# A change to a kernel

A Trainium2 kernel in Tile. Each change is traced through the code before it is run; then its result is given, and at the end why.

## The inputs

The reference program's inputs, by name, type and shape:

~~~text
x: float32 [1, 64, 64, 96]
L0_conv_in_proj_w: float32 [96, 384]
L0_conv_conv_w: float32 [192, 1, 3, 3]
L0_conv_conv_b: float32 [192]
L0_conv_x_proj_w: float32 [192, 38]
L0_conv_dt_proj_w: float32 [6, 192]
L0_conv_dt_proj_b: float32 [192]
L0_conv_A_log: float32 [192, 16]
L0_conv_D_skip: float32 [192]
L0_conv_out_proj_w: float32 [192, 96]
L0_conv_ln_g: float32 [192]
L0_conv_ln_b: float32 [192]
L1_conv_in_proj_w: float32 [384, 96]
L1_conv_conv_w: float32 [192, 1, 3, 3]
L1_conv_conv_b: float32 [192]
L1_conv_x_proj_weight: float32 [4, 38, 192]
L1_conv_dt_projs_weight: float32 [4, 192, 6]
L1_conv_dt_projs_bias: float32 [4, 192]
L1_conv_A_logs: float32 [4, 192, 16]
L1_conv_Ds: float32 [4, 192]
L1_conv_ln_gamma: float32 [192]
L1_conv_ln_beta: float32 [192]
L1_conv_out_proj_w: float32 [96, 192]
~~~

## The kernel

This version passes the check below. Parts that the changes do not touch are left out, as marked.

~~~python
from contextlib import ExitStack
from functools import partial
import concourse.bass as bass
import concourse.tile as tile
from concourse import mybir
from concourse._compat import with_exitstack
from concourse.masks import make_identity
F32 = mybir.dt.float32
BF16 = mybir.dt.bfloat16
AF = mybir.ActivationFunctionType
ALU = mybir.AluOpType
AX = mybir.AxisListType
PSUM = bass.MemoryType.PSUM
DRAM = bass.MemoryType.DRAM
HW = 64
L = HW * HW
DM = 96
DI = 192
# ... lines 19 to 21 left out
TC = 1024
HT = TC // 2
NCH = L // TC
SR = HT // HW
# ... lines 26 to 31 left out
V_CW, V_CB, V_G, V_B, V_D = 0, 9, 10, 11, 12
NV = 16
HALF = (slice(0, 64), slice(64, 128))
# ... lines 35 to 47 left out
):
    nc = tc.nc
    const = ctx.enter_context(tc.tile_pool(name="const", bufs=1))
    pers = ctx.enter_context(tc.tile_pool(name="pers", bufs=1))
    wts = ctx.enter_context(tc.tile_pool(name="wts", bufs=1))
    swp = ctx.enter_context(tc.tile_pool(name="swp", bufs=1))
    dpool = ctx.enter_context(tc.tile_pool(name="dpool", bufs=1, space=DRAM))
# ... lines 55 to 59 left out
    ident = const.tile([128, 128], F32, name="ident")
# ... lines 61 to 63 left out
    for half in HALF:
        nc.vector.memset(pos[half, half], 1.0 / DI)
    fold = const.tile([128, 128], F32, name="fold")
    for half in HALF:
# ... lines 68 to 74 left out
        for half in HALF:
# ... lines 76 to 83 left out
    eps5 = const.tile([128, 1], F32, name="eps5")
    nc.vector.memset(eps5, 1e-5)
    gav = const.tile([DM, DM], F32, name="gav")
# ... lines 87 to 105 left out
    szd = [dpool.tile([3, 128, L // 2], F32, name=f"szd{l}") for l in range(2)]
    xp = ExitStack()
    xT = xp.enter_context(tc.tile_pool(name="xT0", bufs=1)).tile([DM, L], F32, name="xT0")
    st = [pers.tile([DM, 8, 6], F32, name=f"st{l}") for l in range(2)]
    with tc.tile_pool(name="ld", bufs=8) as ld, tc.tile_pool(
        name="ldp", bufs=4, space=PSUM
    ) as ldp:
        xr = x.rearrange("(g p j) c -> g p j c", p=128, j=4)
# ... lines 114 to 182 left out
        for h, half in enumerate(HALF):
# ... lines 184 to 187 left out
    def both(dst, src, queue=nc.sync):
        for half in HALF:
# ... lines 190 to 197 left out
    pe, act, dve, pool, sp = (
        Ordered(e) for e in (nc.tensor, nc.scalar, nc.vector, nc.gpsimd, nc.sync)
    )
    def near_scans(weights):
        xw, dwb = (v[0] for v in weights[:2])
        WN = 4 * NEAR
        with ExitStack() as sc:
            once = sc.enter_context(tc.tile_pool(name="near", bufs=1, reuse_waits="tile"))
            nb = sc.enter_context(tc.tile_pool(name="nearb", bufs=2, reuse_waits="tile"))
            pps = sc.enter_context(tc.tile_pool(name="nearp", bufs=1, space=PSUM, reuse_waits="tile"))
# ... lines 208 to 340 left out
            B, cb, at = [], [], 0
# ... lines 342 to 424 left out
            def add(j):
# ... lines 426 to 434 left out
                for n, m, s in states(j):
                    w = min(n, HW)
                    of = hc[:, s].rearrange("p (s k w) -> p k s w", s=4, w=w)
# ... lines 438 to 448 left out
            def sum_up(T):
# ... lines 450 to 456 left out
                for h, half in enumerate(HALF):
                    for d, cols in enumerate((slice(0, k), slice(HW - k, HW))):
                        of = along(d, ps[half, 2 + d].rearrange("p k w -> p w k")).rearrange(
                            "p w k -> p k w"
                        )
                        of = along(d, of).rearrange("p k (c h r) -> p k c h r", c=NCH, h=2)
# ... lines 463 to 499 left out
    def far_scans(weights):
        xw, dwb, (am, *_) = (v[0] for v in weights)
        with ExitStack() as sc:
            pre = sc.enter_context(tc.tile_pool(name="fpre", bufs=1))
            mn = sc.enter_context(tc.tile_pool(name="fmn", bufs=2))
            pps = sc.enter_context(tc.tile_pool(name="fps", bufs=1, space=PSUM))
# ... lines 506 to 512 left out
            def chunk(k, p, d, c):
# ... lines 514 to 551 left out
                for T in range(3):
# ... lines 553 to 578 left out
                    for m in range(NP):
# ... lines 580 to 584 left out
                        B = pps.tile([128, TC], F32, tag="B", name=f"fB{k}_{T}_{m}")
# ... lines 586 to 603 left out
                    for h, half in enumerate(HALF):
                        if p == 0:
                            to, of = y[T][half, HT * c : HT * (c + 1)], yp[half, halves[h]]
                        else:
                            to = columns(y[T][half], h, slice(cols * c, cols * (c + 1)))
                            of = of_columns(yp[half], h)
# ... lines 610 to 612 left out
    def scans(weights, pps, ready):
        xw, dwb, _ = weights
# ... lines 615 to 620 left out
        pe, act, dve, pool, sp = (
            Ordered(e) for e in (nc.tensor, nc.scalar, nc.vector, nc.gpsimd, nc.sync)
        )
        with ExitStack() as sc:
            pre = sc.enter_context(tc.tile_pool(name="pre", bufs=1, reuse_waits="tile"))
            mn = sc.enter_context(tc.tile_pool(name="mn", bufs=3, reuse_waits="tile"))
            dram = sc.enter_context(tc.tile_pool(name="dram", bufs=3, space=DRAM))
# ... lines 628 to 630 left out
            halves = [slice(0, HT), slice(HT, TC)]
            state = [{} for _ in GROUPS]
# ... lines 633 to 635 left out
            room = [(nm, [128, HT], F32, 1) for nm in ("w", "ln")]
            room += [("turn", [128, HT // 2], F32, 1)]
            room += [(f"{nm}{T}", [128, HT], F32, 1) for nm in ("sp", "su") for T in range(3)]
            room += [("BT", [128, 8, NS], F32, 2)]
            room += [(f"duT{e}", [128, 2, 3, 64], F32, 1) for e in range(4)]
            room += [("B3", [NB, TC], BF16, 3)]
            for tag, shape, kind, bufs in room:
                pre.tile(shape, kind, tag=tag, name=f"{tag}room", bufs=bufs)
# ... lines 644 to 647 left out
            def views(t, c):
                k = SR // 2
                v = t.rearrange("p (r two w) -> p r two w", two=2, w=HW)[:, k * c : k * (c + 1)]
                def part(o):
                    return lambda s: s.rearrange("p (r two w) -> p r two w", two=2, w=HW)[:, :, o, :]
# ... lines 653 to 655 left out
            def prelude(k):
# ... lines 657 to 659 left out
                def turn(T):
                    t = pre.tile([128, HT // 2], F32, tag="turn", name=f"turn{k}_{T}")
                    v = views(u[T], c)[1][0]
                    t3 = t.rearrange("p (r w) -> p r w", w=HW)
                    act.copy(t3, v)
                    act.copy(v[:, :, ::-1], t3)
                def project(h):
                    ps = me["pj", h] = spare(f"pj{k}_{h}", tags[h])
                    for T in range(3):
                        pe.matmul(
                            ps[0:NC], xw[p][HALF[h], d, T, :], chunk(u[T], c)[HALF[h]],
                            start=(T == 0), stop=(T == 2),
                        )
                def projected(h):
                    act.copy(xd[0:NC, halves[h]], me["pj", h][0:NC])
                def first_part(h):
                    if h == 0:
                        me["B3"] = pre.tile([NB, TC], BF16, tag="B3", name=f"B3{k}", bufs=3)
                    act.copy(me["B3"][:, halves[h]], me["pj", h][0:NB])
# ... lines 679 to 683 left out
                def next_part(part, h):
                    q = slice(0, 64 - 32 * part)
                    act.copy(me["B3"][q, halves[h]], me["pj", h][q])
                def rows():
                    me["C"] = dram.tile([NS, TC], F32, tag="C", name=f"C{k}")
                    sp.dma_start(out=me["C"], in_=xd[NC - NS : NC])
                def tokens_B():
                    ps = me["ps"] = spare(f"tB{k}", "v" if k else "b0")
                    for q in range(8):
                        pe.transpose(
                            ps[:, 32 * q : 32 * (q + 1)],
                            xd[0:32, 128 * q : 128 * (q + 1)], ident[0:32, 0:32],
                        )
                def tokens_B_out():
                    t = me["BT"] = pre.tile([128, 8, NS], F32, tag="BT", name=f"BT{k}", bufs=2)
                    act.copy(
# ... lines 700 to 703 left out
                def tokens_du(e):
                    ps = me["ps"] = me["tu", e] = spare(
                        f"tu{k}_{e}", "v" if k else ("y2", "v", "b0", "b1")[e]
                    )
                    for T in range(3):
                        pe.transpose(
                            ps[:, 128 * T : 128 * (T + 1)],
                            me["su", T][:, 128 * e : 128 * (e + 1)], ident,
                        )
                def tokens_du_out(e):
                    t = me["duT", e] = pre.tile(
                        [128, 2, 3, 64], F32, tag=f"duT{e}", name=f"duT{k}_{e}"
                    )
                    copy = act.copy if k or e < 2 else dve.tensor_copy
                    copy(t, me["tu", e][:, 0:384].rearrange("p (b h c) -> p h b c", h=2, c=64))
                def delta(T):
                    def begin():
                        ps = me["pd", T] = spare(f"pd{k}_{T}", tags[2 + T])
                        for h, half in enumerate(HALF):
# ... lines 723 to 726 left out
                    def new(nm, own):
                        t = me[nm, T] = pre.tile(
                            [128, HT], F32, tag=f"{nm}{T}" if own else nm, name=f"{nm}{k}_{T}"
# ... lines 730 to 733 left out
                    def positive():
                        act.activation(new("sp", True), me["pd", T], AF.Relu)
                    def exponent():
                        act.activation(new("w", False), me["su", T], AF.Exp, scale=-1.0)
                    def logarithm():
                        act.activation(new("ln", False), me["w", T], AF.Ln, bias=one)
                    def plus():
                        act.activation(me["pd", T], me["w", T], AF.Identity, bias=one)
                    def missed():
                        dve.scalar_tensor_tensor(
                            me["w", T], me.pop(("pd", T)), -1.0, me["w", T], ALU.add, ALU.subtract
# ... lines 745 to 747 left out
                    def whole():
                        pool.tensor_add(me["sp", T], me["sp", T], me["ln", T])
                    def times():
                        pool.tensor_mul(me["su", T], me["sp", T], chunk(u[T], c))
                    def by_scalar():
# ... lines 753 to 758 left out
                        act.activation(w, w, AF.Exp, scale=-1.0)
                        act.activation(w1, w, AF.Identity, bias=one)
                        act.activation(ln, w, AF.Ln, bias=one)
                    def by_vector():
                        w, ln = me["wl", T]
                        dve.scalar_tensor_tensor(
                            w, me["w1", T], -1.0, w, ALU.add, ALU.subtract
                        )
                        dve.tensor_sub(ln, ln, w)
                        dve.scalar_tensor_tensor(
                            new("sp", True), me["pd", T], 0.0, ln, ALU.max, ALU.add
                        )
                        dve.tensor_mul(new("su", True), me["sp", T], chunk(u[T], c))
                    if k == 0:
                        return begin, by_scalar, by_vector
                    return [
                        begin, absolute, positive, exponent, logarithm, plus, missed,
                        found, whole, times,
                    ]
                def spread(T):
                    for nm, of in (("dt", "sp"), ("du", "su")):
                        t = me[nm, T] = pre.tile(
                            [128, TC], F32, tag=f"{nm}{T}", name=f"{nm}{k}_{T}"
                        )
                        queue = sp if k or nm == "dt" else pool
                        both(t.rearrange("p (h t) -> p h t", h=2), me[of, T], queue)
                steps = []
                if k == 0:
                    first(
                        project, projected, rows, delta, spread, tokens_B, tokens_B_out,
# ... lines 789 to 791 left out
                if (p, d) == (1, 0):
                    steps += [(-17 + T, lambda T=T: turn(T)) for T in range(3)]
                at = {
# ... lines 795 to 797 left out
                for h in range(2):
                    o = at[h]
                    steps += [
                        (o[0], lambda h=h: project(h)),
# ... lines 802 to 808 left out
                steps += zip(at[2:], (rows, tokens_B, tokens_B_out))
                for T in range(3):
# ... lines 811 to 814 left out
                    early.append((PER * (k - 1) + begin[0], begin[1]))
                    steps += others
                steps += [(18.5 + e, lambda e=e: tokens_du(e)) for e in range(4)]
                steps += [(19 + e, lambda e=e: tokens_du_out(e)) for e in range(4)]
                steps += [(18 + 2 * T, lambda T=T: spread(T)) for T in range(3)]
                steps += products(k)
                return steps
            def first(
                project, projected, rows, delta, spread, tokens_B, tokens_B_out,
                first_part, less_part, next_part, tokens_du, tokens_du_out,
            ):
                parts = [delta(T) for T in range(3)]
                for h in range(2):
                    project(h)
# ... lines 829 to 835 left out
                for T, (begin, by_scalar, by_vector) in enumerate(parts):
# ... lines 837 to 859 left out
                for e, engine in enumerate((act, dve, dve, pool)):
# ... lines 861 to 865 left out
            def products(k):
# ... lines 867 to 870 left out
                steps = []
                for i, (slot, counts) in enumerate(turns):
# ... lines 873 to 875 left out
                    for s, count in enumerate(counts):
                        steps += [
                            (slot + s + 0.1, lambda i=i, at=at: product(k, i, *at))
                            for at in todo[:count]
                        ]
                        del todo[:count]
                return steps
            def product(k, i, e, h, n, engine=act):
                me = state[k]
                if (h, n) == (0, 0):
                    me["bT", i, e] = mn.tile(
                        [128, 2, 3, 2, 64], F32, tag="bT", name=f"bT{k}_{i}{e}", bufs=7
                    )
                q = 2 * (2 * i + 1) + n
                (act.mul if engine is act else engine.tensor_scalar_mul)(
# ... lines 891 to 893 left out
            def in_psum(c, ready):
                r = ready["r", c] = pps.tile([128, HT], F32, tag="y0", name=f"r{c}")
                act.copy(r, chunk(u[0], c))
            def early_norms():
                steps = []
                squares = [chunk(u[T], 0) for T in range(3)]
                for c, lead, at, end in ((3, 0, 3, 9), (2, 4, 9, 15), (1, 12, 15, 21)):
                    me, mean = {}, chunk(u[1], c)
                    def average(me, c, of, T, what):
                        if T == 0:
                            me[what] = spare(f"{what}{c}")
                        pe.matmul(me[what], pos, of[T], start=(T == 0), stop=(T == 2))
                    def keep(me, mean):
                        act.copy(mean, me["em"])
# ... lines 908 to 911 left out
                    def root(me, c):
                        act.activation(chunk(u[0], c), me["ev"], AF.Ln, bias=eps5)
                        act.activation(chunk(u[0], c), chunk(u[0], c), AF.Exp, scale=-0.5)
                    of = [chunk(y[T], c) for T in range(3)]
                    for T in range(3):
                        steps += [
                            (lead + T, partial(average, me, c, of, T, "em")),
                            (at + 2 * T, partial(centre, T, c, mean)),
                            (at + 2 * T + 1, partial(square, T, c)),
                            (end + T, partial(average, me, c, squares, T, "ev")),
                        ]
                    steps += [(lead + 2.5, partial(keep, me, mean)), (end + 2.5, partial(root, me, c))]
                me, of = {}, [chunk(y[T], 0) for T in range(3)]
                for T, at in enumerate((24, 26, 28)):
                    steps += [(at, partial(average, me, 0, of, T, "em"))]
                steps += [(28, lambda: ready.update(mean=me["em"]))]
                steps += [(23.2, partial(in_psum, 3, ready))]
                return [(PER * (len(GROUPS) - 1) + at, step) for at, step in steps]
# ... lines 930 to 936 left out
            def fetch_c(k, m):
                cb = state[k]["C", m] = mn.tile([128, TC], F32, tag="cb", name=f"cb{k}_{m}")
                for h, half in enumerate(HALF):
                    q = 2 * m + h
                    sp.dma_start(
# ... lines 942 to 950 left out
            def stage_t(j):
                k, T, m = units[j]
                ps = live["b", j] = pps.tile([128, TC], F32, tag="b1", name=f"b{j}")
                for e in range(4):
                    t = state[k]["bT", m // 2, e]
                    for h in range(2):
                        q = e + 4 * h
                        pe.transpose(
                            ps[:, 128 * q : 128 * (q + 1)],
                            t[:, h, T].rearrange("p n c -> p (n c)"), ident,
                        )
            def stage_a(j):
                k, T, m = units[j]
                p, d, c = GROUPS[k]
                a = live["a", j] = mn.tile([128, TC], F32, tag="a", name=f"a{j}")
                act.activation(
                    a, state[k]["dt", T], AF.Exp, scale=am[p][:, 0, d, T, m : m + 1]
                )
            def stage_b(j):
                k, T, m = units[j]
                dve.tensor_mul(live["b", j], live["b", j], state[k]["du", T])
            def stage_s(j):
                k, T, m = units[j]
                p, d, c = GROUPS[k]
                h = live["h", j] = mn.tile([128, TC], F32, tag="h", name=f"h{j}")
                first = 0 if d == 0 else NCH - 1
                dve.tensor_tensor_scan(
                    along(d, h), along(d, live.pop(("a", j))), along(d, live.pop(("b", j))),
                    0.0 if c == first else carry[:, T, m : m + 1], ALU.mult, ALU.add,
                )
            def stage_k(j):
                k, T, m = units[j]
                p, d, c = GROUPS[k]
                if c != (NCH - 1 if d == 0 else 0):
                    act.copy(carry[:, T, m : m + 1], along(d, live["h", j])[:, TC - 1 : TC])
            def stage_c(j):
                k, T, m = units[j]
                hc = live["hc", j] = mn.tile([128, TC], F32, tag="hc", name=f"hc{j}", bufs=4)
                pool.tensor_mul(hc, live.pop(("h", j)), state[k]["C", m])
            def stage_r(j):
                k, T, m = units[j]
                p, d, c = GROUPS[k]
                v = live.pop(("hc", j))
                if m == 0:
                    ps = live["y", T] = pps.tile([128, HT], F32, tag=f"y{T}", name=f"ys{j}")
                    parts = [(chunk(y[T], c), lambda s: s)] if (p, d) != (1, 0) else views(y[T], c)
                    for q, (view, f) in enumerate(parts):
                        pe.matmul(f(ps), ident, view, start=(q == 0), stop=False)
                ps = live["y", T]
                for h, half in enumerate(HALF):
                    pe.matmul(
                        ps[half], fold[:, 0:64], v[:, halves[h]], start=False, stop=(m == NP - 1)
                    )
            def stage_y(j):
                k, T, m = units[j]
                p, d, c = GROUPS[k]
                if m == NP - 1:
                    ps = live.pop(("y", T))
                    parts = [(chunk(y[T], c), lambda s: s)] if (p, d) != (1, 1) else views(y[T], c)
                    for view, f in parts:
                        act.copy(view, f(ps))
            steps = [
                (PER * (k - 1) + slot, n, step)
                for k in range(len(GROUPS)) for n, (slot, step) in enumerate(prelude(k))
            ]
            steps += [(at, len(steps) + n, step) for n, (at, step) in enumerate(early_norms())]
            steps.sort(key=lambda at: at[:2])
            def unit(step, at):
                if 0 <= at < N:
                    step(at)
            for j in range(N + LAG + 2):
                for ahead, odd in ((4, 0), (1, 1)):
                    k, i = divmod(j + ahead, PER)
                    if i % 6 == 0 and 0 <= k < len(GROUPS):
                        fetch_c(k, i // 3 + odd)
                unit(stage_B if j % 2 else stage_t, j + 1)
                while early and early[0][0] < j + 1:
                    early.pop(0)[1]()
                unit(stage_a, j + 2)
                if j % 2 == 0:
                    unit(stage_b, j)
                unit(stage_r, j - LAG)
                unit(stage_s, j)
                unit(stage_k, j - 1)
                unit(stage_y, j - LAG - 1)
                unit(stage_c, j - 1)
                while steps and steps[0][0] < j + 1:
                    steps.pop(0)[2]()
    def start_y(mul, ds, T, s=slice(0, L // 2)):
        mul(y[T][:, s], u[T][:, s], ds[:, T : T + 1])
    def head(l, xT, w):
# ... lines 1042 to 1168 stand in the diff
            fin = sc.enter_context(tc.tile_pool(name=f"fin{l}", bufs=3, reuse_waits="tile"))
            fps = sc.enter_context(tc.tile_pool(name=f"fps{l}", bufs=2, space=PSUM, reuse_waits="tile"))
            order = range(NCH - 1, -1, -1)
            sz = {}
            for c in order:
                for T in range(3):
                    t = sz[c, T] = fin.tile(
                        [128, HT], F32, tag=f"sz{T}", name=f"szt{l}_{c}_{T}", bufs=4
                    )
                    nc.sync.dma_start(out=t, in_=szd[l][T, :, HT * c : HT * (c + 1)])
                cut = slice(TC * c, TC * (c + 1))
                nc.sync.dma_start(out=xT[:, cut], in_=xs[:, cut])
            live = {}
            def centre(c):
                cut = slice(HT * c, HT * (c + 1))
                pm = fps.tile([128, HT], F32, tag="m", name=f"m_{l}_{c}")
                for T in range(3):
                    nc.tensor.matmul(pm, pos, y[T][:, cut], start=(T == 0), stop=(T == 2))
                for T in range(3):
                    nc.vector.tensor_sub(y[T][:, cut], y[T][:, cut], pm)
                    sq = live[c, T] = fin.tile([128, HT], F32, tag=f"sq{T}", name=f"sq{l}_{c}_{T}")
                    nc.scalar.activation(sq, y[T][:, cut], AF.Square)
            def scale(c):
                cut = slice(HT * c, HT * (c + 1))
                pv = fps.tile([128, HT], F32, tag="v", name=f"v_{l}_{c}", bufs=1)
                for T in range(3):
                    nc.tensor.matmul(pv, pos, live[c, T], start=(T == 0), stop=(T == 2))
                rstd = live[c] = fin.tile([128, HT], F32, tag="rstd", name=f"rstd{l}_{c}")
                if c == order[0]:
                    load_exp_ln()
                nc.scalar.activation(rstd, pv, AF.Ln, bias=eps5)
                nc.scalar.activation(rstd, rstd, AF.Exp, scale=-0.5)
            def gated(c):
                cut = slice(HT * c, HT * (c + 1))
                rstd = live.pop(c)
                for T in range(3):
                    q = live[c, T] = fin.tile([128, HT], F32, tag=f"g{T}", name=f"g{l}_{c}_{T}")
                    gain, bias = v[:, T, V_G : V_G + 1], v[:, T, V_B : V_B + 1]
                    nc.vector.scalar_tensor_tensor(
                        q, y[T][:, cut], gain, rstd, ALU.mult, ALU.mult
                    )
                    nc.vector.scalar_tensor_tensor(q, q, bias, sz[c, T], ALU.add, ALU.mult)
            def project(c):
                gs = [live.pop((c, T)) for T in range(3)]
                po = fps.tile([DM, 2, HT], F32, tag="o", name=f"o{l}_{c}")
                for T in range(3):
                    for h, half in enumerate(HALF):
                        nc.tensor.matmul(
                            po[:, h], op[half, T, :], gs[T][half], start=(T == 0), stop=(T == 2)
                        )
                for h in range(2):
                    g = 2 * c + h
                    cut = slice(g * 512, (g + 1) * 512)
                    nc.vector.tensor_add(xT[:, cut], po[:, h], xT[:, cut])
                    nc.vector.bn_stats(w["next"][:, g, :], xT[:, cut])
                    nc.sync.dma_start(out=xs[:, cut], in_=xT[:, cut])
            steps = (centre, lambda c: (scale(c), gated(c)), project)
            for i in range(NCH + len(steps) - 1):
                for lag, step in enumerate(steps):
                    if 0 <= i - lag < NCH:
                        step(order[i - lag])
    def last_tail(w, xT, pps, ready):
        op, v = w["op"], w["v"]
        with ExitStack() as sc:
            fin = sc.enter_context(tc.tile_pool(name="fin1", bufs=1, reuse_waits="tile"))
            order = range(NCH - 1, -1, -1)
            blocks = range(3)
            sz, live = {}, dict(ready)
            def cut(c):
                return slice(HT * c, HT * (c + 1))
            for c in order:
                for T in blocks:
                    sz[c, T] = fin.tile([128, HT], F32, tag=f"sz{c}{T}", name=f"szt{c}_{T}")
            for c in order:
                for T in blocks:
                    sp.dma_start(out=sz[c, T], in_=szd[1][T, :, cut(c)])
                xc = slice(TC * c, TC * (c + 1))
                sp.dma_start(out=xT[:, xc], in_=xs[:, xc])
            def gain(T):
                return v[:, T, V_G : V_G + 1]
            def bias(T):
                return v[:, T, V_B : V_B + 1]
            def centre(T):
                dve.tensor_sub(y[T][:, cut(0)], y[T][:, cut(0)], live["mean"])
            def square(T):
                sq = live["sq", T] = fin.tile([128, HT], F32, tag=f"sq{T}", name=f"sq{T}")
                act.activation(sq, y[T][:, cut(0)], AF.Square)
# ... lines 1256 to 1259 left out
            def root(c):
                r = live["r", c] = pps.tile([128, HT], F32, tag="y0", name=f"r{c}")
                if c:
                    act.copy(r, u[0][:, cut(c)])
                    return
                low = live["low"] = fin.tile([128, HT], F32, tag="low", name="low")
                act.activation(low, live["var"], AF.Ln, bias=eps5)
                act.activation(r, low, AF.Exp, scale=-0.5)
                act.activation(low, low, AF.Exp, scale=-0.5)
            def result(c, T):
                q = live["g", c, T] = fin.tile(
                    [128, HT], F32, tag=f"g{T}", name=f"g{c}_{T}", bufs=3
                )
                return q
            def scaled(c, T):
                if c == 3:
                    if T != 1:
                        live["q3"] = pps.tile([128, TC], F32, tag="b1", name=f"q{c}{T}")
                    q = live["q3"][:, cut(T % 2)]
# ... lines 1279 to 1281 left out
                dve.scalar_tensor_tensor(
                    q, y[T][:, cut(c)], gain(T), live["r", c], ALU.mult, ALU.mult
                )
            def gated(c, T):
                dve.scalar_tensor_tensor(
                    result(c, T), live["q", c, T], bias(T), sz[c, T], ALU.add, ALU.mult
                )
            def pool_scaled(c, T):
                pool.tensor_mul(
                    result(c, T), y[T][:, cut(c)], u[0][:, cut(c)] if c else live["low"]
                )
            def affine(c, T):
                q = live["g", c, T]
                act.activation(q, q, AF.Identity, bias=bias(T), scale=gain(T))
            def pool_gated(c, T):
                q = live["g", c, T]
                pool.tensor_mul(q, q, sz[c, T])
            def project(c):
                po = pps.tile([128, TC], F32, tag=f"b{1 - c % 2}", name=f"o{c}")[0:DM]
                po = live["o", c] = po.rearrange("p (h t) -> p h t", h=2)
                for T in blocks:
                    for h, half in enumerate(HALF):
                        pe.matmul(
                            po[:, h], op[half, T, :], live["g", c, T][half],
                            start=(T == 0), stop=(T == 2),
                        )
            def add(c):
                for h in range(2):
                    s = cut(2 * c + h)
                    dve.tensor_add(xT[:, s], live["o", c][:, h], xT[:, s])
            def tokens(c):
                for h in range(2):
                    g = 2 * c + h
                    pt = pps.tile([128, HT], F32, tag="y0" if g == 1 else "v", name=f"t{g}")
                    pt = pt[:, 0 : 4 * DM].rearrange("p (j c) -> p j c", j=4)
                    for j in range(4):
                        t = slice(g * HT + 128 * j, g * HT + 128 * (j + 1))
                        pe.transpose(pt[:, j], xT[:, t], ident[0:DM, 0:DM])
                    ob = fin.tile([128, 4, DM], F32, tag="ob", name=f"ob{g}", bufs=4)
                    (dve.tensor_copy if g == 1 else act.copy)(ob, pt)
                    (act if g == 1 else sp).dma_start(
# ... lines 1323 to 1338 left out
            project(3)
# ... lines 1340 to 1349 left out
            add(3)
# ... lines 1351 to 1355 left out
            project(2)
# ... lines 1357 to 1364 left out
            project(1)
            add(2)
            tokens(2)
            project(0)
            add(1)
            tokens(1)
            add(0)
            tokens(0)
    for l in range(2):
        w = {"st": st[l], "next": st[1]}
        ipw_s = w["ipw"] = wts.tile([DM, 2 * DI], F32, name=f"ipw{l}")
        nc.sync.dma_start(out=ipw_s, in_=ipw[l])
        v = w["v"] = wts.tile([128, 3, NV], F32, name=f"v{l}")
        op = w["op"] = wts.tile([128, 3, DM], F32, name=f"op{l}")
        for half in HALF:
            nc.sync.dma_start(out=v[half], in_=vec[l].rearrange("(b p) n -> p b n", b=3))
        for half in HALF:
            nc.sync.dma_start(out=op[half], in_=opw[l].rearrange("(b p) n -> p b n", b=3))
        ds = w["ds"] = wts.tile([128, 3], F32, name=f"ds{l}")
        nc.vector.reduce_sum(ds, v[:, :, V_D : V_D + 4], axis=AX.X)
        sw = scan_weights(l)
        head(l, xT, w)
        xp.close()
        if l:
            sums = ctx.enter_context(
                tc.tile_pool(name="pps", bufs=1, space=PSUM, reuse_waits="tile")
# ... lines 1391 to 1393 left out
        else:
            covered = near_scans(sw)
            with tc.If(covered < 1):
                for T in range(3):
                    start_y(nc.scalar.mul, ds, T)
                far_scans(sw)
        xp = ExitStack()
        xT = xp.enter_context(tc.tile_pool(name=f"xT{l + 1}", bufs=1, reuse_waits="tile")).tile(
            [DM, L], F32, name=f"xT{l + 1}"
        )
        last_tail(w, xT, sums, ready) if l else tail(l, w, xT)
    xp.close()
def _packed(inputs):
# ... lines 1407 to 1412 left out
    vec = np.zeros((2, DI, NV), f)
    for l, (c, g, b) in enumerate(((c0, "ln_g", "ln_b"), (c1, "ln_gamma", "ln_beta"))):
        vec[l, :, V_CW : V_CW + 9] = c("conv_w").reshape(DI, 9)
# ... lines 1416 to 1420 left out
    def direction(l, k):
        if l == 0:
            return c0("x_proj_w"), c0("dt_proj_w"), c0("A_log"), c0("dt_proj_b")
        return (
            c1("x_proj_weight")[k].T,
            c1("dt_projs_weight")[k].T,
            c1("A_logs").reshape(4, DI, NS)[k],
# ... lines 1428 to 1432 left out
    lo, hi = slice(0, 128), slice(128, DI)
    for l in range(2):
        for p in range(2):
            for d in range(2):
                xw, dw, al, bi = direction(l, 2 * p + d)
                for T, rows, ch in ((d, lo, lo), (2, slice(64 * d, 64 * d + 64), hi)):
# ... lines 1439 to 1448 left out
    return {
        "x": a["x"].reshape(L, DM), "ipw": ipw, "opw": opw, "vec": vec, "xpw": xpw,
        "dtw": dtw, "alb": alb, "gavg": gavg,
    }
def kernel(**inputs):
# ... lines 1454 to 1457 left out
    arrays, args = {}, []
    for name, v in _packed(inputs).items():
        v = np.ascontiguousarray(v)
        arrays[f"in_{name}_dram"] = v
        args.append(
            nc.dram_tensor(
# ... lines 1464 to 1466 left out
    args.append(nc.dram_tensor("out_0_dram", (L, DM), F32, kind="ExternalOutput").ap())
    with tile.TileContext(nc) as tc:
        two_ss2d_layers(tc, *args)
    r = run_bass_kernel_spmd(nc, [arrays], core_ids=[0])
    return r.results[0]["out_0_dram"].reshape(1, HW, HW, DM)
~~~

## The check

Each version is built for the chip and then run in the instruction-level simulator with its race detector on. The run must end, and the outputs must be finite and agree with the reference within bounds. A version can fail by a data race, a semaphore race, a deadlock, NaN or inf, wrong values, a read of memory that it has not written, or a refusal by the build. The simulator fills memory that was never written with NaN and refuses most reads of bytes that still belong to an earlier tile. Tile gives a tile its slot at its first write; tiles of one tag take their slots in the order in which the code first writes them, while other ready work may be reordered; a deadlock over slots is found when the kernel is built.

## Change 1, to the kernel above

~~~diff
--- before.py
+++ after.py
@@ -1042,127 +1042,194 @@
         ipw_s, v, ds = w["ipw"], w["v"], w["ds"]
         with ExitStack() as sc:
             cv = sc.enter_context(tc.tile_pool(name=f"cv{l}", bufs=1, reuse_waits="tile"))
-            cw = sc.enter_context(tc.tile_pool(name=f"cw{l}", bufs=3, reuse_waits="tile"))
-            cvp = sc.enter_context(tc.tile_pool(name=f"cvp{l}", bufs=2, space=PSUM, reuse_waits="tile"))
+            cw = sc.enter_context(tc.tile_pool(name=f"cw{l}", bufs=4, reuse_waits="tile"))
+            cvp = sc.enter_context(tc.tile_pool(name=f"cvp{l}", bufs=1, space=PSUM, reuse_waits="tile"))
             pad = [cv.tile([128, NCH, SR + 2, HW + 2], F32, name=f"pad{l}_{b}") for b in range(3)]
             for t in pad:
-                nc.gpsimd.memset(t[:, :, :, 0:1], 0.0)
-                nc.gpsimd.memset(t[:, :, :, HW + 1 : HW + 2], 0.0)
-                nc.gpsimd.memset(t[HALF[0], 0, 0, 1 : HW + 1], 0.0)
-                nc.gpsimd.memset(t[HALF[1], NCH - 1, SR + 1, 1 : HW + 1], 0.0)
+                pool.memset(t[:, :, :, 0:1], 0.0)
+                pool.memset(t[:, :, :, HW + 1 : HW + 2], 0.0)
+                pool.memset(t[HALF[0], 0, 0, 1 : HW + 1], 0.0)
+                pool.memset(t[HALF[1], NCH - 1, SR + 1, 1 : HW + 1], 0.0)
+            diag = cv.tile([128, 9, 128], F32, name=f"diag{l}")
+            for k in range(9):
+                act.mul(diag[:, k, :], ident, v[:, 2, V_CW + k : V_CW + k + 1])
             gst = cv.tile([DM, 7], F32, name=f"gst{l}")
             gm, rs, shift = gst[:, 2:3], gst[:, 5:6], gst[:, 6:7]
-            nc.vector.bn_aggr(gst[:, 0:2], w["st"].rearrange("p a b -> p (a b)"))
-            pm = cvp.tile([DM, 1], F32, tag="z", name=f"pm{l}", bufs=3)
-            nc.tensor.matmul(pm, gav, gst[:, 0:1], start=True, stop=True)
-            nc.vector.tensor_copy(gm, pm)
-            nc.vector.tensor_sub(gst[:, 3:4], gst[:, 0:1], gm)
-            nc.vector.tensor_mul(gst[:, 3:4], gst[:, 3:4], gst[:, 3:4])
-            nc.vector.tensor_add(gst[:, 4:5], gst[:, 3:4], gst[:, 1:2])
-            pv = cvp.tile([DM, 1], F32, tag="z", name=f"pv{l}", bufs=3)
-            nc.tensor.matmul(pv, gav, gst[:, 4:5], start=True, stop=True)
-            nc.scalar.activation(rs, pv, AF.Ln, bias=eps5[0:DM])
-            nc.scalar.activation(rs, rs, AF.Exp, scale=-0.5)
-            nc.vector.scalar_tensor_tensor(shift, gm, -1.0, rs, ALU.mult, ALU.mult)
-            xn = cv.tile([DM, L], F32, name=f"xn{l}")
-            for g in range(8):
-                s = slice(g * 512, (g + 1) * 512)
-                if g % 2 == 0:
-                    nc.vector.tensor_scalar(xn[:, s], xT[:, s], gm, rs, ALU.subtract, ALU.mult)
-                else:
-                    nc.scalar.activation(xn[:, s], xT[:, s], AF.Identity, bias=shift, scale=rs)
-            xr = xn.rearrange("p (r w) -> p r w", w=HW)
+            dve.bn_aggr(gst[:, 0:2], w["st"].rearrange("p a b -> p (a b)"))
+            W2 = HW + 2
+            accs = cvp.tile([128, 5 * HT], F32, name=f"accs{l}")
+            small = accs[:, 4 * SR * W2 : 4 * SR * W2 + 8]
+            pe.matmul(small[0:DM, 0:1], gav, gst[:, 0:1], start=True, stop=True)
+            dve.tensor_copy(gm, small[0:DM, 0:1])
+            dve.tensor_sub(gst[:, 3:4], gst[:, 0:1], gm)
+            dve.tensor_mul(gst[:, 3:4], gst[:, 3:4], gst[:, 3:4])
+            dve.tensor_add(gst[:, 4:5], gst[:, 3:4], gst[:, 1:2])
+            pe.matmul(small[0:DM, 1:2], gav, gst[:, 4:5], start=True, stop=True)
+            act.activation(rs, small[0:DM, 1:2], AF.Ln, bias=eps5[0:DM])
+            act.activation(rs, rs, AF.Exp, scale=-0.5)
+            ws = cv.tile([DM, 2 * DI], F32, name=f"ws{l}")
+            bias = cv.tile([128, 5], F32, name=f"bias{l}")
+            dve.scalar_tensor_tensor(shift, gm, -1.0, rs, ALU.mult, ALU.mult)
+            for cut in (slice(0, 64), slice(64, DI), slice(DI, 2 * DI)):
+                dve.tensor_scalar_mul(ws[:, cut], ipw_s[:, cut], rs)
+            def offset(to, of, n):
+                pe.matmul(
+                    small[to, 2 + n : 3 + n], ipw_s[:, of : of + to.stop - to.start], shift,
+                    start=True, stop=True,
+                )
+            for half in HALF:
+                offset(half, 0, 0)
+            for n in (1, 2):
+                for half in HALF:
+                    offset(half, 64 * n, n)
+            offset(slice(0, 128), DI, 3)
+            for half in HALF:
+                offset(half, DI + 128, 4)
+            dve.tensor_copy(bias, small[:, 2:7])
+            live = {}
+            def room(name):
+                return cvp.tile([128, HT], F32, tag="in", name=name, bufs=3)
             def project(b, c):
-                ps = cvp.tile([128, HT], F32, tag="in", name=f"in{l}_{b}_{c}", bufs=3)
+                ps = live["in", b, c] = room(f"in{l}_{b}_{c}")
                 for h, half in enumerate(HALF):
                     g = 2 * c + h
-                    nc.tensor.matmul(
-                        ps[half], ipw_s[:, 64 * b : 64 * b + 64], xn[:, g * 512 : (g + 1) * 512],
+                    pe.matmul(
+                        ps[half], ws[:, 64 * b : 64 * b + 64], xT[:, g * 512 : (g + 1) * 512],
                         start=True, stop=True,
                     )
-                nc.scalar.copy(
-                    pad[b][:, c, 1 : SR + 1, 1 : HW + 1], ps.rearrange("p (r w) -> p r w", w=HW)
+            def padded(b, c):
+                act.activation(
+                    pad[b][:, c, 1 : SR + 1, 1 : HW + 1],
+                    live.pop(("in", b, c)).rearrange("p (r w) -> p r w", w=HW),
+                    AF.Identity, bias=bias[:, b : b + 1],
                 )
             def borders(b):
-                ps = cvp.tile([128, 2, NCH, HW], F32, tag="ed", name=f"ed{l}_{b}")
-                lhs = ipw_s[:, 64 * b : 64 * b + 64]
-                for h, half in enumerate(HALF):
-                    for below in range(2):
-                        row = [SR * (2 * c + h + below) - 1 + below for c in range(NCH)]
-                        cs = [c for c in range(NCH) if 0 <= row[c] < HW]
-                        s = slice(cs[0], cs[-1] + 1)
-                        nc.tensor.matmul(
-                            ps[half, below, s], lhs, xr[:, row[cs[0]] : row[cs[-1]] + 1 : 2 * SR],
-                            start=True, stop=True,
-                        )
-                        nc.scalar.copy(
-                            pad[b][half, s, (SR + 1) * below, 1 : HW + 1], ps[half, below, s]
-                        )
-            def gate(b, c):
-                ps = cvp.tile([128, HT], F32, tag="z", name=f"z{l}_{b}_{c}", bufs=3)
+                t, n = pad[b], NCH - 1
+                row = slice(1, HW + 1)
+                h0, h1 = HALF
+                sp.dma_start(out=t[h1, :, 0, row], in_=t[h0, :, SR, row])
+                sp.dma_start(out=t[h0, 1:, 0, row], in_=t[h1, :n, SR, row])
+                sp.dma_start(out=t[h0, :, SR + 1, row], in_=t[h1, :, 1, row])
+                sp.dma_start(out=t[h1, :n, SR + 1, row], in_=t[h0, 1:, 1, row])
+            def gate01(g):
+                ps = live["z", g] = room(f"z{l}_{g}")
+                pe.matmul(
+                    ps, ws[:, DI : DI + 128], xT[:, g * 512 : (g + 1) * 512], start=True, stop=True
+                )
+            def gated01(g):
+                c, h = divmod(g, 2)
+                sz = cw.tile([128, HT], F32, tag="sz", name=f"sz{l}_{g}")
+                act.activation(sz, live.pop(("z", g)), AF.Silu, bias=bias[:, 3:4])
+                for b, half in enumerate(HALF):
+                    sp.dma_start(
+                        out=szd[l][b, HALF[h], HT * c : HT * (c + 1)], in_=sz[half]
+                    )
+            def gate2(c):
+                ps = live["z2", c] = room(f"z{l}_2_{c}")
                 for h, half in enumerate(HALF):
                     g = 2 * c + h
-                    nc.tensor.matmul(
-                        ps[half], ipw_s[:, DI + 64 * b : DI + 64 * b + 64],
-                        xn[:, g * 512 : (g + 1) * 512], start=True, stop=True,
-                    )
-                sz = cw.tile([128, HT], F32, tag="sz", name=f"sz{l}_{b}_{c}")
-                nc.scalar.activation(sz, ps, AF.Silu)
-                nc.sync.dma_start(out=szd[l][b, :, HT * c : HT * (c + 1)], in_=sz)
-            taps = [(i, j) for i in range(3) for j in range(3)]
-            W2 = HW + 2
-            def finish(b, cut, of):
-                nc.scalar.activation(
-                    u[b][:, cut].rearrange("p (c r w) -> p c r w", r=SR, w=HW), of, AF.Silu,
+                    pe.matmul(
+                        ps[half], ws[:, DI + 128 : 2 * DI], xT[:, g * 512 : (g + 1) * 512],
+                        start=True, stop=True,
+                    )
+            def gated2(c):
+                sz = cw.tile([128, HT], F32, tag="sz", name=f"sz{l}_2_{c}")
+                act.activation(sz, live.pop(("z2", c)), AF.Silu, bias=bias[:, 4:5])
+                sp.dma_start(out=szd[l][2, :, HT * c : HT * (c + 1)], in_=sz)
+            taps = [(i, j) for i in (1, 0, 2) for j in range(3)]
+            def weight(b, i, j):
+                k = V_CW + 3 * i + j
+                return v[:, b, k : k + 1]
+            def source(b, s, i, j):
+                return pad[b][:, s, i : i + SR, j : j + HW]
+            def silu(b, cut, of):
+                act.activation(
+                    u[b][:, cut].rearrange("p (c r w) -> p c r w", r=SR, w=HW), of(), AF.Silu,
                     bias=v[:, b, V_CB : V_CB + 1],
                 )
-                start_y(nc.scalar.mul, ds, b, cut)
-            def conv_by_products(b, c):
-                ps = cvp.tile([128, HT], F32, tag="in", name=f"cp{l}_{b}_{c}", bufs=3)
-                for k, (i, j) in enumerate(taps):
-                    nc.tensor.matmul(
-                        ps.rearrange("p (r w) -> p r w", w=HW), diag[:, k, :],
-                        pad[b][:, c, i : i + SR, j : j + HW],
-                        start=(k == 0), stop=(k == len(taps) - 1),
-                    )
-                finish(
-                    b, slice(HT * c, HT * (c + 1)), ps.rearrange("p (c r w) -> p c r w", c=1, w=HW)
-                )
-            def conv(b, s):
-                n = s.stop - s.start
-                room = cw.tile([128, 2, SR, W2], F32, tag="acc", name=f"acc{l}_{b}_{s.start}")
-                room = room[:, 0:n]
-                acc = room.rearrange("p c r w -> p c (r w)")[:, :, 0 : SR * W2 - 2]
-                for k, (i, j) in enumerate(taps):
-                    o = i * W2 + j
-                    src = pad[b].rearrange("p c r w -> p c (r w)")[
-                        :, s, o : o + SR * W2 - 2
-                    ]
-                    wk = v[:, b, V_CW + k : V_CW + k + 1]
-                    if k == 0:
-                        nc.vector.tensor_scalar_mul(acc, src, wk)
-                    else:
-                        nc.vector.scalar_tensor_tensor(acc, src, wk, acc, ALU.mult, ALU.add)
-                finish(b, slice(HT * s.start, HT * s.stop), room[:, :, :, 0:HW])
-            for b in (0, 1, 2):
-                project(b, 0)
-                project(b, 1)
-                borders(b)
-            for b in (2, 0, 1):
-                project(b, 2)
-                project(b, 3)
-            diag = cv.tile([128, len(taps), 128], F32, name=f"diag{l}")
-            for k in range(len(taps)):
-                nc.scalar.mul(diag[:, k, :], ident, v[:, 2, V_CW + k : V_CW + k + 1])
-            conv(0, slice(0, 2))
-            for c in range(NCH - 1):
-                conv_by_products(2, c)
-            for b, c in ((1, 0), (0, 2), (1, 2)):
-                conv(b, slice(c, c + 2))
-            conv(2, slice(NCH - 1, NCH))
-            for b in range(3):
-                for c in range(NCH):
-                    gate(b, c)
+            def whole(of):
+                return live.pop(of).rearrange("p (c r w) -> p c r w", c=1, w=HW)
+            def tap_pe(b, c, k):
+                if k == 0:
+                    live["cp", c] = room(f"cp{l}_{b}_{c}")
+                i, j = taps[k]
+                pe.matmul(
+                    live["cp", c].rearrange("p (r w) -> p r w", w=HW), diag[:, 3 * i + j, :],
+                    source(b, c, i, j), start=(k == 0), stop=(k == 8),
+                )
+            def tap_dve(b, c, k):
+                i, j = taps[k]
+                o = i * W2 + j
+                acc = accs[:, 2 * SR * W2 * (c // 2) :][:, 0 : 2 * SR * W2]
+                live["acc", b, c] = acc.rearrange("p (c r w) -> p c r w", r=SR, w=W2)
+                acc = acc.rearrange("p (c t) -> p c t", c=2)[:, :, 0 : SR * W2 - 2]
+                of = pad[b].rearrange("p c r w -> p c (r w)")[:, c : c + 2, o : o + SR * W2 - 2]
+                wk = weight(b, i, j)
+                if k == 0:
+                    dve.tensor_scalar_mul(acc, of, wk)
+                else:
+                    dve.scalar_tensor_tensor(acc, of, wk, acc, ALU.mult, ALU.add)
+            def tap_act(b, c, k):
+                t = cw.tile(
+                    [128, HT], F32, tag="tap" if k else "sum", name=f"tap{l}_{b}_{c}_{k}",
+                    bufs=3 if k else 2,
+                )
+                live["tap" if k else "sum", b, c, k] = t
+                act.mul(t.rearrange("p (r w) -> p r w", w=HW), source(b, c, *taps[k]), weight(b, *taps[k]))
+            def tap_pool(b, c, k):
+                acc = live["sum", b, c, 0]
+                pool.tensor_add(acc, acc, live.pop(("tap", b, c, k)))
+            steps = []
+            def at(t, step, *args):
+                steps.append((t, len(steps), partial(step, *args)))
+            t = 0.0
+            for b, order in ((0, (2, 3, 1, 0)), (2, (3, 2, 1, 0)), (1, (3, 2, 1, 0))):
+                for c in order:
+                    at(t, project, b, c)
+                    at(t + 0.95, padded, b, c)
+                    t += 0.9
+                at(t + 1.0, borders, b)
+            for c in range(3):
+                for k in range(9):
+                    at(t + 0.9 * k, tap_pe, 2, c, k)
+                t += 8.1
+                at(t + 0.1, silu, 2, slice(HT * c, HT * (c + 1)), partial(whole, ("cp", c)))
+            for g in range(8):
+                at(t, gate01, g)
+                at(t + 0.5, gated01, g)
+                t += 0.5
+            for c in range(NCH):
+                at(t, gate2, c)
+                at(t + 0.9, gated2, c)
+                t += 0.9
+            t = 2.6
+            for b, c in ((0, 2), (0, 0), (1, 0)):
+                for k in range(9):
+                    at(t, tap_dve, b, c, k)
+                    t += 1.3
+                at(
+                    t + 0.1, silu, b, slice(HT * c, HT * (c + 2)),
+                    lambda b=b, c=c: live.pop(("acc", b, c))[:, :, :, 0:HW],
+                )
+            t = 6.2
+            for b, c in ((2, 3), (1, 3), (1, 2)):
+                for k in range(9):
+                    at(t - 1.5, tap_act, b, c, k)
+                    if k:
+                        at(t, tap_pool, b, c, k)
+                        t += 1.3
+                at(
+                    t + 0.1, silu, b, slice(HT * c, HT * (c + 1)),
+                    partial(whole, ("sum", b, c, 0)),
+                )
+                t += 0.1
+            for n, (b, c) in enumerate(((2, 2), (0, 2), (1, 2), (2, 0), (0, 0), (1, 0))):
+                at(
+                    t + 1.5 + 2.5 * n, start_y, pool.tensor_scalar_mul, ds, b,
+                    slice(HT * c, HT * (c + 2)),
+                )
+            for _, _, step in sorted(steps, key=lambda at: at[:2]):
+                step()
     def tail(l, w, xT):
         op, v = w["op"], w["v"]
         with ExitStack() as sc:
~~~

### Trace

1. The hunk rewrites most of `head`, in this order.
   - `cw` goes from 3 to 4 bufs and `cvp` from 2 to 1. The memsets move to the ordered `pool`.
   - `diag` is built early, by `act.mul`.
   - The statistics use `small`, a slice of the new PSUM tile `accs` [128, 2560].
   - `xn` is replaced by the scaled weights `ws` and a `bias` [128, 5].
   - `project` is split into `project` and `padded`. `borders` becomes four DMAs inside `pad[b]`. The gates become `gate01` and `gate2`.
   - The taps run on four engines: `tap_pe`, `tap_dve` (into `accs`), `tap_act` and `tap_pool` (tags "tap" with 3 bufs, "sum" with 2).
   - All of these steps are sorted by a time and then a count. `start_y` moves to Pool.

2. PSUM space. `accs` is 2560 x 4 = 10240 bytes, five banks. Tag "in" has 3 bufs of 2048 bytes, three banks. The total is eight, and a partition has eight. The `sums` pool is opened after `head` returns, so it does not overlap.

3. Does `small` collide with the accumulators? SR = 512/64 = 8 and W2 = 66, so `small` is columns 2112 to 2119. The accumulators are 0 to 1055 for c = 0 and 1056 to 2111 for c = 2. The bytes are disjoint. All of `small` lies in bank 4 (2048 to 2559). Each of its matmuls is a single one with `start=True`; the Trainium skill's page on PSUM says this clears bits and not data, so the earlier columns keep their values. Later accumulation in `accs` is done by the Vector engine, which ignores those bits.

4. Is `bias` complete? `offset` writes columns 2 to 6: n = 0, 1, 2 on both halves, n = 3 on 0:128, n = 4 on both halves. `small[:, 2:7]` is therefore fully written. The algebra holds: (x - gm)·rs equals x·rs + shift, so `ws` uses rs, and `offset` multiplies the unscaled `ipw_s` by shift.

5. Operands. `tap_dve` reads one SBUF tensor and one PSUM tensor (`acc`), with an SBUF pointer scalar, so there is only one PSUM tensor input. `tap_pool` and `start_y` touch SBUF only. Each run of `acc` has 8·66 - 2 = 526 elements; the largest o is 2·66 + 2 = 134, and 134 + 526 = 660, the size of a pad chunk (10·66). Silu reads up to 7·66 + 63 = 525. All in range.

6. The border DMAs. Half 1 row 0 of c comes from half 0 row 8 of c. Half 0 row 0 of c comes from half 1 row 8 of c - 1. Half 0 row 9 comes from half 1 row 1 of c, and half 1 row 9 from half 0 row 1 of c + 1. These are the right neighbours, and the two image edges come from the memsets. The content is right; the time is the next question.

7. Times of `project`, `padded` and `borders`, with t += 0.9 per project.
   - b = 0: projects at 0, 0.9, 1.8, 2.7; the last padded at 3.65; borders at 3.6 + 1.0 = 4.6.
   - b = 2: projects at 3.6 (c = 3), 4.5, 5.4, 6.3; padded(2, 3) at 4.55; borders(2) at 7.2 + 1.0 = 8.2.
   - b = 1: projects at 7.2 to 9.9; borders(1) at 11.8.

8. `taps` takes i in (1, 0, 2), so k = 0, 1, 2 read rows 1 to 8 and need no border; k = 3 is the first with i = 0, reading row 0. For `tap_dve` on (0, 2), k = 0 is at 2.6, after padded(0, 2) at 0.95 and padded(0, 3) at 1.85. k = 3 is at 2.6 + 3.9 = 6.5, after borders(0) at 4.6. That chain is fed in time.

9. `tap_act` on (2, 3), starting at t = 6.2.
   - k = 0: `at(t - 1.5, ...)` gives 4.7, after padded(2, 3) at 4.55.
   - k = 1: also 4.7; pool at 6.2; t becomes 7.5.
   - k = 2: 6.0; pool at 7.5; t becomes 8.8.
   - k = 3: 7.3.

   Is row 0 of `pad[2]` chunk 3 written by 7.3? Its writers for columns 1 to 64 are the first two DMAs of `borders(2)`, and that step is at 8.2. The memset of row 0 covers `t[HALF[0], 0, 0, ...]`, which is chunk 0 only; the column memsets cover columns 0 and 65. `padded` writes rows 1 to 8. So nothing writes that row before the read.

10. Can anything rescue the order? The final loop calls the steps in sorted time order, so the `act.mul` of k = 3 is emitted before the DMAs exist in the program. Dependencies come from the access history: the later DMA becomes a write after that read and waits for it. Thus the activation reads row 0 of chunk 3 before its data on every schedule, in both halves. k = 4 (8.8 + 1.3 - 1.5 = 8.6) comes after 8.2 and is fine. The fault is in k = 3 alone. The bytes are either never written or left from an earlier tile.

11. The other two Scalar/Pool groups: (1, 3) starts at t = 6.2 + 10.4 + 0.1 = 16.7, so its k = 3 is at 17.8, after borders(1) at 11.8. (1, 2) is later. `tap_pe` starts at 10.8, after borders(2).

12. Reuse of `accs`. (0, 2) uses columns 1056 up; (0, 0) and (1, 0) both have c//2 = 0, hence columns 0 to 1055. (0, 0) ends with t = 2.6 + 18·1.3 = 26.0; its silu is `at(t + 0.1)`, 26.1. The loop does not advance t, so `tap_dve(1, 0, 0)` is at 26.0 and overwrites the same columns by `tensor_scalar_mul` before the silu of (0, 0) is emitted. Distinct `live` keys do not separate the memory. Block 0, chunks 0 and 1, would get one tap of block 1: finite wrong values, a second certain fault, emitted later.

13. Slots. "in" holds at most two or three rooms, since each is read within 0.95 of its last write. "tap" has at most three live, each popped by the pool add soon after; "sum" has two, and the third group starts after the first silu. Each reuse follows its release in program order, so no slot cycle appears. Bank 2 is shared by both accumulators, but it is one tensor, and Tile orders two engines on one bank within a tensor. The body of `Ordered` is left out.

14. Weighing. Two faults hold on every schedule: the k = 3 tap of (2, 3) reads a border row without a prior writer (time 7.3), and (1, 0) overwrites (0, 0) before its silu (26.0 against 26.1). The first is met earlier, in layer 0, and is a read of memory with no data of this tile. NaN on the way is its other possible face. The forecast is a refused or unwritten read.

Verdict before the run: it reads memory that it has not written, or goes out of bounds (chance of passing: 3 in 100).

### Result

The version read memory that it had not written, or went out of bounds.

~~~text
RuntimeError: Attempt to read data for sbuf tensor pad0_2_255 (id: 48) accessed memory that's partially uninitialized
~~~

## Trying a fix

Steps 9 and 10 found it: `pad0_2_255` is `pad` of layer 0, block 2, whose chunk 3 row 0 the k = 3 tap reads at 7.3, before `borders(2)` at 8.2. Step 12's overwrite of `accs` at 26.0 is mended too.

~~~diff
--- before.py
+++ after.py
@@ -1209,8 +1209,8 @@
                     t += 1.3
                 at(
-                    t + 0.1, silu, b, slice(HT * c, HT * (c + 2)),
+                    t, silu, b, slice(HT * c, HT * (c + 2)),
                     lambda b=b, c=c: live.pop(("acc", b, c))[:, :, :, 0:HW],
                 )
-            t = 6.2
+            t = 7.2
             for b, c in ((2, 3), (1, 3), (1, 2)):
                 for k in range(9):
~~~

The first border tap of (2, 3) moves to 8.3, after the DMAs at 8.2. The silu of (0, 0) now ties with the first tap of (1, 0) at 26.0 and wins by its lower count. Tile counts and space stay the same; at most two "tap" tiles are live, and `start_y` begins at 40.2, after every silu. What remains is an unseen ordering or race fault in the left-out lines. Chance of passing: 87 in 100.

The patched version passed the check.

The pass confirms that the patched order is accepted. The patch cures both orderings: border tap k = 3 now follows the DMAs, and the `silu` of (0, 0) precedes the first tap of (1, 0). It delays the whole `tap_act` and `tap_pool` series, and the `start_y` steps after it, by 1.0 in emission time, and gives up nothing of the change. Neither edit was run alone, so the second is supported by the code only. The patched version was not run on a chip.

## Why change 1 failed

The deciding rule is that Tile takes dependencies from the order in which the program emits the accesses, so a write emitted later cannot feed this read. It waits for the read instead. A chip would be harmed too: it would convolve whatever bytes lay in the border row. In the kernel before the change `borders(b)` was called before every `conv`, and each `conv` had its own "acc" tile.

The trace in hindsight. Steps 7 to 10 decided it, and the message settles step 10's doubt: the bytes were never written.

Step 13 is false in "each is read within 0.95 of its last write": for `tap_pe` the last tap of chunk 0 is at 10.8 + 7.2 = 18.0 and its `silu` at 19.0, so 1.0.

Step 12's second fault recounts correctly, but no result shows it. Step 13 left the body of `Ordered` open.

To carry over. When a change sorts hand-timed steps into emission order, check for each read that the step that writes its bytes sorts before it, and that the next step to overwrite them sorts after it; at equal times the count decides. Here the reads to check are the first tap that leaves the interior rows, against the step that writes that border, and each `silu`, against the next user of its accumulator columns.
